# A change to a kernel

A Trainium2 kernel in raw Bass. Each change is traced through the code before it is run; then its result is given, and at the end why.

## The inputs

From the reference program:

~~~python
kernel_name = 'mk_seq_preln_d1_jaxref_r4_292138'
_drawn_inputs = setup_inputs
def setup_inputs(seed: int=0):
    np.random.seed(seed)
    _w = jnp.asarray
    def _L0_attn_setup():
        import jax, jax.numpy as jnp
        import numpy as np
        DIM = 256
        N_HEADS = 16
        HEAD_DIM = DIM // N_HEADS
        D_LATENT = 64
        B, T = (1, 1024)
        key = jax.random.key(seed)
        ks = jax.random.split(key, 6)
        s = 0.02
        return {'x': jax.random.normal(ks[0], (B, T, DIM), dtype=jnp.float32), 'W_DKV': jax.random.normal(ks[1], (DIM, D_LATENT), dtype=jnp.float32) * s, 'W_UK': jax.random.normal(ks[2], (D_LATENT, DIM), dtype=jnp.float32) * s, 'W_UV': jax.random.normal(ks[3], (D_LATENT, DIM), dtype=jnp.float32) * s, 'W_UQ': jax.random.normal(ks[4], (DIM, DIM), dtype=jnp.float32) * s, 'W_O': jax.random.normal(ks[5], (DIM, DIM), dtype=jnp.float32) * s}
    _L0_attn_in = _L0_attn_setup()
    def _L0_ffn_setup():
        import jax, jax.numpy as jnp
        import numpy as np
        D_MODEL = 256
        D_FF = 512
        NUM_EXPERTS = 8
        TOP_K = 2
        BATCH, SEQ = (2, 512)
        key = jax.random.key(seed)
        ks = jax.random.split(key, 5)
        s = 0.02
        x = jax.random.normal(ks[0], (BATCH, SEQ, D_MODEL), jnp.float32)
        Wr = jax.random.normal(ks[1], (D_MODEL, NUM_EXPERTS), jnp.float32) * s
        temp = jnp.ones((1,), jnp.float32)
        W1 = jax.random.normal(ks[2], (NUM_EXPERTS, D_MODEL, 2 * D_FF), jnp.float32) * s
        b1 = jnp.zeros((NUM_EXPERTS, 2 * D_FF), jnp.float32)
        W2 = jax.random.normal(ks[3], (NUM_EXPERTS, D_FF, D_MODEL), jnp.float32) * s
        b2 = jnp.zeros((NUM_EXPERTS, D_MODEL), jnp.float32)
        return {'x': x, 'Wr': Wr, 'temp': temp, 'W1': W1, 'b1': b1, 'W2': W2, 'b2': b2}
    _L0_ffn_in = _L0_ffn_setup()
    _d = {'L0_attn_x': _L0_attn_in['x'], 'L0_attn_W_DKV': _L0_attn_in['W_DKV'], 'L0_attn_W_UK': _L0_attn_in['W_UK'], 'L0_attn_W_UV': _L0_attn_in['W_UV'], 'L0_attn_W_UQ': _L0_attn_in['W_UQ'], 'L0_attn_W_O': _L0_attn_in['W_O'], 'L0_ffn_Wr': _L0_ffn_in['Wr'], 'L0_ffn_temp': _L0_ffn_in['temp'], 'L0_ffn_W1': _L0_ffn_in['W1'], 'L0_ffn_b1': _L0_ffn_in['b1'], 'L0_ffn_W2': _L0_ffn_in['W2'], 'L0_ffn_b2': _L0_ffn_in['b2']}
    _x0 = _d['L0_attn_x']
    _d['L0_attn_x'] = jax.random.normal(jax.random.fold_in(jax.random.key(seed), 1), (4, 1024, 256), dtype=_x0.dtype)
    del _x0
    return _d
def setup_inputs(seed=0):
    import zlib
    import numpy as np
    out = dict(_drawn_inputs(seed))
    spreads = {'L0_ffn_b1': (0.0, 0.8), 'L0_ffn_b2': (0.0, 0.8)}
    factors = {'L0_attn_W_DKV': 8.0,
     'L0_attn_W_UK': 8.0,
     'L0_attn_W_UV': 8.0,
     'L0_attn_W_UQ': 8.0,
     'L0_attn_W_O': 8.0,
     'L0_ffn_W1': 3.029,
     'L0_ffn_W2': 3.007}
    for name, (base, spread) in spreads.items():
        noise = np.random.default_rng([zlib.crc32(name.encode()), seed]).standard_normal(out[name].shape)
        drawn = base * np.exp(spread * noise) if base else spread * noise
        out[name] = jnp.asarray(drawn.astype(out[name].dtype))
    for name, factor in factors.items():
        out[name] = (out[name] * factor).astype(out[name].dtype)
    return out
~~~

## The kernel

This version passes the check below. Parts that the changes do not touch are left out, as marked.

~~~python
import math
from contextlib import ExitStack
import concourse.bass as bass
from concourse import mybir
F32 = mybir.dt.float32
F32R = mybir.dt.float32r
BF16 = mybir.dt.bfloat16
I32 = mybir.dt.int32
ALU = mybir.AluOpType
ACT = mybir.ActivationFunctionType
AX = mybir.AxisListType
P = 128
BATCH, SEQ, D = 4, 1024, 256
NTOK = BATCH * SEQ
DC = D // P
# ... lines 16 to 18 left out
NQUAD = BATCH * HEADS // QUAD
# ... lines 20 to 50 left out
def project_phase(nc, block, life, dram, stacks, room, x, w_dkv, w_uk, w_uv, w_uq):
    with ExitStack() as ctx:
# ... lines 53 to 56 left out
        def sem(name):
            return life.enter_context(nc.semaphore(name))
# ... lines 59 to 62 left out
        wuq = sb("a_wuq", [P, DC, D])
        wuk = sb("a_wuk", [LAT, D])
        wuq_rh = sb("a_wuq_rh", [P, DC, D])
        wuk_rh = sb("a_wuk_rh", [LAT, D])
        wuv = sb("a_wuv", [LAT, D])
        x_in = pair(sb, "a_x", [P, TPC, D])
# ... lines 69 to 75 left out
        xn = pair(sb, "a_xn", [P, TPC, D])
# ... lines 77 to 80 left out
        v_out = pair(sb, "a_v", [P, TPC, D])
# ... lines 82 to 117 left out
        def _(sp):
# ... lines 119 to 146 left out
            for n in range(NCHUNK):
                step(n)
                if n == STACKS_AT:
                    stored(NCHUNK // BATCH)
# ... lines 151 to 200 left out
        def _(act):
            def turned(n, c):
                act.wait_ge(xT_ps_ok, n + 1)
                nc.scalar.activation(xnT[c][:].rearrange("p c n -> p (c n)"), tv_ps[:], ACT.Copy).then_inc(xnT_ok, 1)
            def first(n, c, s):
                act.wait_ge(qk_ps_ok[s], n + 1)
                act.wait_ge(part_out[s][c], (rounds(n, c) + 1) * 16)
                nc.scalar.activation(part[s][c][:, :, (0, 2)[s], :], qk_ps[s][:], ACT.Copy).then_inc(part1_ok[s], 1)
            def second(n, c, s):
                act.wait_ge(rest_ok[s], n + 2)
                nc.scalar.activation(part[s][c][:, :, 1, :], rest[s][c][:], ACT.Copy).then_inc(part2_ok[s], 1)
            def leave_v(n, c):
                act.wait_ge(v_ps_ok, n + 1)
                act.wait_ge(v_st[c], (rounds(n, c) + 1) * 16)
                nc.scalar.activation(v_out[c][:].rearrange("p t d -> p (t d)"), tv_ps[:], ACT.Copy).then_inc(v_ok, 1)
# ... lines 216 to 272 left out
        def _(pe):
# ... lines 274 to 282 left out
            def step(n, c, left):
# ... lines 284 to 306 left out
                for t in range(TPC):
                    last = nc.tensor.matmul(tv_ps[:, t * D:(t + 1) * D], ckvT[:, t * P:(t + 1) * P], wuv[:],
# ... lines 309 to 330 left out
class Stacks:
# ... lines 332 to 347 left out
    def load(self, sp, g):
# ... lines 349 to 358 left out
        sp.dma_start(self.v[g % 2][:], self.dram["v"].rearrange("(b t p) d -> b p t d", b=BATCH, p=P)[
# ... lines 360 to 375 left out
W_COLS = W1_COLS + FC * D
# ... lines 377 to 439 left out
def attention_phase(nc, block, life, dram, stacks, projected, room, banks, route, weights):
# ... lines 441 to 460 left out
    def sem(name):
        return life.enter_context(nc.semaphore(name))
# ... lines 463 to 488 left out
    route.follow(place["turn", NQUAD - 1] % NM, prob_sc_ok, prob_ok, pv_ok, max_done, rows_ok, v_aug_ok, acc_out,
# ... lines 490 to 493 left out
    def _(sp):
# ... lines 495 to 505 left out
        for g in range(NQUAD + 2):
# ... lines 507 to 518 left out
            if g == NQUAD - 1:
                route.sync_first(sp)
            if g == NQUAD:
                route.sync_second(sp)
            if g >= 2:
                store(g - 2)
            if g in (8, 12, NQUAD - 1):
                route.denominators(sp, (8, 12, NQUAD - 1).index(g))
            if g in (11, 14):
                route.store_inverse(sp, (11, 14).index(g))
            if g == NQUAD:
                route.sync_third(sp)
# ... lines 531 to 533 left out
    def _(pool):
# ... lines 535 to 545 left out
        route.constants(pool)
        for unit in range(TOTAL):
# ... lines 548 to 551 left out
            if unit == ROOT_AT:
                route.inverse_root(pool)
            if unit in SCATTER_AT:
                n = SCATTER_AT.index(unit)
                route.first_scatter(pool, (2 * n, 2 * n + 1))
# ... lines 557 to 563 left out
    def _(dve):
# ... lines 565 to 586 left out
        for unit in range(TOTAL):
            g = unit // UNITS
            if unit in INVERT_AT:
                route.invert(dve, INVERT_AT.index(unit))
# ... lines 591 to 606 left out
    def _(act):
        def acc_copy(g, half):
# ... lines 609 to 611 left out
            nc.scalar.activation(ctx_out[g % 2][:, half * HALF:(half + 1) * HALF], acc_ps[:],
                                 ACT.Copy).then_inc(acc_out[half], 1)
        def rows_copy(g):
# ... lines 615 to 617 left out
            nc.scalar.activation(max_rows[g % 2][:], turned_ps(g), ACT.Copy).then_inc(rows_ok, 1)
        for unit in range(-LEAD, TOTAL):
# ... lines 620 to 628 left out
            if unit == POWER_AT:
                route.exponent(act, 0)
# ... lines 631 to 639 left out
    def _(pe):
# ... lines 641 to 703 left out
        for unit in range(TOTAL + LEAD + LAG):
            if turned_at(unit) is not None:
                max_rows_transposed(turned_at(unit))
            for n in range(unit * QUAD, (unit + 1) * QUAD):
# ... lines 708 to 711 left out
                if TOTAL <= unit < TOTAL + LEAD:
                    route.between(pe, n - TOTAL * QUAD)
# ... lines 714 to 716 left out
BT = SEQ // P
REGION = NTOK + P
ROW_W, ROW_ID, ROW = D, D + 1, D + 2
# ... lines 720 to 742 left out
class Route:
    def __init__(self, nc, life, early, freed, low, bias, banks, dram, x, w_o, w_r, temp, b_dram, weights, loaded,
                 second_row, out):
        def sem(name):
            return life.enter_context(nc.semaphore(name))
# ... lines 748 to 753 left out
        self.wo = freed("c_wo", [P, DC, D])
# ... lines 755 to 757 left out
        self.selectors = weights.raw[:, W_STAGES, 1, 0:BT * D].rearrange("p (t n) -> p t n", t=BT)
        self.x2 = [freed("c_x2_0", [P, BT, D])]
        self.scale = freed("c_scale", [P, DC, SEQ])
        self.x2.append(freed("c_x2_1", [P, BT, D]))
# ... lines 762 to 764 left out
        self.first_row = [early("c_first_row0", [P, BT, ROW]), low("c_first_row1", [P, BT, ROW])]
        self.second_row = [low("c_second_row0", [P, BT, ROW]), second_row]
# ... lines 767 to 805 left out
        self.second_weight = two(early, "r_second_weight", [P, BT])
        self.chosen = early("r_chosen", [P, EXPERTS, BT], BF16)
        self.before = early("r_before", [P, P], BF16)
# ... lines 809 to 841 left out
        self.step = sem("c_step")
# ... lines 843 to 849 left out
        self.copy_ok = sem("c_copy_ok")
# ... lines 851 to 858 left out
        self.first_in_slot = two(sem, "r_first_in_slot")
        self.second_in_slot = sem("r_second_in_slot")
        self.second_ok = sem("r_second_ok")
# ... lines 862 to 864 left out
        self.tables_ok = sem("r_tables_ok")
# ... lines 866 to 892 left out
    def heads_of(self, b):
        return self.heads[:] if b < BATCH - 1 else self.last_heads
    def load_heads(self, sp, b):
        if 0 < b < BATCH - 1:
            sp.wait_ge(self.proj_ok, b * PAIRS)
        context = self.dram["ctx"].rearrange("g (q s) n -> s (g q) n", s=2)[0]
        sp.dma_start(self.heads_of(b), context[b * D:(b + 1) * D, :].rearrange("(c p) n -> p c n", p=P)).then_inc(
# ... lines 900 to 938 left out
    def sync(self, sp):
# ... lines 940 to 947 left out
        sp.dma_start(self.out[NTOK:OUT_ROWS, :], pad_row[:, 0:D]).then_inc(self.spare_st, 16)
# ... lines 949 to 951 left out
        sp.wait_ge(self.second_in_slot, 16 * BT * 2)
# ... lines 953 to 959 left out
        for e in range(EXPERTS):
            first = sp.value_load(self.pad_slot[0:1, e:e + 1], min_val=0, max_val=EXPERTS * REGION - P)
            sp.dma_start(dram["rows"][bass.ds(first, P), :], pad_row[:]).then_inc(self.spare_st, 16)
    def rows_written(self, eng, batches):
        for p in range(2):
            eng.wait_ge(self.first_in_slot[p], 16 * BT * ((batches + 1 - p) // 2))
        eng.wait_ge(self.second_in_slot, 16 * BT * batches)
    def pads_written(self, eng):
        eng.wait_ge(self.spare_st, 16 * (2 + EXPERTS))
    def tokens_written(self, eng):
        for p in range(2):
            eng.wait_ge(self.x2_st[p], 16 * BATCH // 2)
    def constants(self, pool):
        nc = self.nc
        for tile, value in ((self.ident, 0.0), (self.before, 1.0), (self.ones, 1.0), (self.start, 0.0),
                            (self.ones_row, 1.0), (self.minus_half, -0.5)):
            nc.gpsimd.memset(tile[:], value).then_inc(self.zeroed, 1)
        pool.wait_ge(self.zeroed, 6)
        nc.gpsimd.affine_select(out=self.ident[:], in_=self.ident[:], compare_op=ALU.not_equal, fill=1.0, base=0,
                                pattern=[[-1, P]], channel_multiplier=1).then_inc(self.const_ok, 1)
        nc.gpsimd.affine_select(out=self.before[:], in_=self.before[:], compare_op=ALU.is_gt, fill=0.0, base=0,
                                pattern=[[1, P]], channel_multiplier=-1).then_inc(self.const_ok, 1)
        for tile, pattern, base0, by in ((self.order, [[0, BT], [-1, EXPERTS]], EXPERTS, 0),
                                         (self.token_f, [[P, BT]], 0, 1),
                                         (self.tile_index, [[1, TABLE]], 0, 0),
                                         (self.region, [[REGION, EXPERTS]], 0, 0),
                                         (self.apart[:, 0:1], [[0, 1]], -AHEAD_OF * REGION, 0),
                                         (self.apart[:, 1:SEGMENTS], [[0, EXPERTS]], REGION, 0)):
            nc.gpsimd.iota(tile[:], pattern, base=base0, channel_multiplier=by,
                           allow_small_or_imprecise_dtypes=True).then_inc(self.const_ok, 1)
    def inverse_root(self, pool):
        nc, var_eps, root, newton = self.nc, self.var_eps, self.root, self.newton
        pool.wait_ge(self.mean_var_ok, 1)
        nc.gpsimd.tensor_scalar(var_eps[:], self.mean_var[:, :, 1], EPS, None, ALU.add).then_inc(self.root_chain, 1)
        pool.wait_ge(self.root_chain, 1)
        nc.gpsimd.tensor_tensor(root[:], var_eps[:], self.minus_half[:], ALU.pow).then_inc(self.root_chain, 1)
        pool.wait_ge(self.root_chain, 2)
        nc.gpsimd.tensor_tensor(newton[:], root[:], root[:], ALU.mult).then_inc(self.root_chain, 1)
        pool.wait_ge(self.root_chain, 3)
        nc.gpsimd.tensor_tensor(newton[:], newton[:], var_eps[:], ALU.mult).then_inc(self.root_chain, 1)
        pool.wait_ge(self.root_chain, 4)
        nc.gpsimd.tensor_scalar(newton[:], newton[:], -0.5, 1.5, ALU.mult, ALU.add).then_inc(self.root_chain, 1)
        pool.wait_ge(self.root_chain, 5)
        nc.gpsimd.tensor_tensor(self.rstd[:], root[:], newton[:], ALU.mult).then_inc(self.rstd_ok, 1)
    def scatter(self, pool, b, k, row, done, these=range(BT)):
        pool.wait_ge(self.slot_ok, TOP * b + k + 1)
        for t in these:
            to = bass.IndirectOffsetOnAxis(ap=self.slot[b % 2][:, k, t:t + 1], axis=0)
            self.nc.gpsimd.indirect_dma_start(out=self.dram["rows"], out_offset=to, in_=row[:, t, :],
                                              in_offset=None).then_inc(done, 16)
    def first_scatter(self, pool, these):
        self.scatter(pool, 0, 0, self.first_row[0], self.first_in_slot[0], these)
    def gpsimd(self, pool):
        nc, pad_row = self.nc, self.pad_row
        pool.wait_ge(self.first_in_slot[0], 16 * BT)
        nc.gpsimd.tensor_copy(self.first_row[0][:, :, ROW_W], self.second_weight[0][:]).then_inc(self.second_ok, 1)
        pool.wait_ge(self.second_ok, 1)
        self.scatter(pool, 0, 1, self.first_row[0], self.second_in_slot)
        for p in range(2):
            pool.wait_ge(self.ctx_st[p], 32 * (NQUAD // 2))
        nc.gpsimd.memset(pad_row[:], 0.0).then_inc(self.zeroed, 1)
        pool.wait_ge(self.zeroed, 7)
        nc.gpsimd.iota(pad_row[:, ROW_ID:ROW].bitcast(I32), [[0, 1]], base=NTOK,
# ... lines 1023 to 1028 stand in the diff
            nc.gpsimd.tensor_copy(second_row[:, :, ROW_ID].bitcast(I32), self.token_id[b % 2][:]).then_inc(
                self.second_ok, 1)
            pool.wait_ge(self.second_ok, 2 * b + 1)
            pool.wait_ge(self.copy_ok, b)
            self.scatter(pool, b, 1, second_row, self.second_in_slot)
    def invert(self, dve, b):
        dve.wait_ge(self.den_in_ok[b % 2], 16 * (b // 2 + 1))
        if b:
            dve.wait_ge(self.inv_den_st, 16 * b)
        self.nc.vector.reciprocal(self.inv_den[:], self.den_in[b % 2][:]).then_inc(self.inv_den_ok, 1)
    def vector(self, dve):
        nc = self.nc
        done = [0]
        top, one_hot, rank, key = self.top, self.one_hot, self.rank, self.key
        start, base, place, running = self.start, self.base, self.place, self.running
        def then(ins):
            done[0] += 1
            ins.then_inc(self.step, 1)
            dve.wait_ge(self.step, done[0])
        def wide(ap, n=EXPERTS):
            return ap.unsqueeze(2).to_broadcast([P, ap.shape[1], n])
        def scale_heads(b):
            dve.wait_ge(self.heads_in_ok, 16 * (b + 1))
            dve.wait_ge(self.scale_in_ok, 16 * DC * (b + 1))
            for k in range(SCALES):
                half = slice(k // DC * CHUNK, (k // DC + 1) * CHUNK)
                nc.vector.tensor_tensor(self.heads[:, k % DC, half], self.heads[:, k % DC, half],
                                        self.scale[:, k % DC, half], ALU.mult).then_inc(self.heads_ok, 1)
        def scale_last_heads():
            heads = self.last_heads
            dve.wait_ge(self.heads_in_ok, 16 * BATCH)
            for k in range(SCALES):
                dve.wait_ge(self.spread_ok, k + 1)
                half = slice(k // DC * CHUNK, (k // DC + 1) * CHUNK)
                nc.vector.tensor_tensor(heads[:, k % DC, half], heads[:, k % DC, half], self.wide[k][:],
                                        ALU.mult).then_inc(self.heads_ok, 1)
        def residual(b):
            x2 = self.x2[b % 2]
            dve.wait_ge(self.x_in_ok[b % 2], 16 * (b // 2 + 1))
            for t in range(PAIRS):
                dve.wait_ge(self.proj_ok, b * PAIRS + t + 1)
                rows = x2[:, 2 * t:2 * t + 2, :]
                nc.vector.tensor_tensor(rows, rows, self.project_bank(b, t)[:].rearrange("p (i d) -> p i d", i=2),
                                        ALU.add).then_inc(self.x2_ok, 1)
                if t:
                    statistics(b, t - 1)
                if b == 2 and t == 1:
                    select_heads()
                    self.invert(dve, 3)
            last = statistics(b, PAIRS - 1)
            then(last)
        def select_heads():
            dve.wait_ge(self.pv_ok, TOTAL)
            columns = self.ident[:].rearrange("p (h t) -> p t h", t=BT).unsqueeze(3)
            nc.vector.tensor_copy(self.selectors.rearrange("p t (h d) -> p t h d", d=HD),
                                  columns.to_broadcast([P, BT, HEADS, HD])).then_inc(self.selectors_ok, 1)
        def statistics(b, t):
            dve.wait_ge(self.x2_ok, b * PAIRS + t + 1)
            for i in range(2):
                last = nc.vector.bn_stats(self.stats[:, 2 * t + i, :], self.x2[b % 2][:, 2 * t + i, :])
            return last
        def moments(b):
            for t in range(BT):
                last = nc.vector.bn_aggr(self.mean_var[:, t, :], self.stats[:, t, :])
# ... lines 1093 to 1098 left out
        def first_normalise():
            x2, row = self.x2[0], self.first_row[0]
            dve.wait_ge(self.rstd_ok, 1)
            for t in range(PAIRS + 1):
                if t < PAIRS:
                    for i in (2 * t, 2 * t + 1):
                        last = nc.vector.tensor_scalar(row[:, i, 0:D], x2[:, i, :], self.mean_var[:, i, 0:1],
# ... lines 1106 to 1144 left out
        def slots(b):
            first_row, power, total, token_f = self.first_row[b % 2], self.power, self.total, self.token_f
            if b == 3:
                dve.wait_ge(self.second_in_slot, 16 * BT * 2)
            then(nc.vector.tensor_tensor(base[:], self.region[:], start[:], ALU.add))
            nc.vector.tensor_copy(first_row[:, :, ROW_ID].bitcast(I32), token_f[:])
# ... lines 1151 to 1166 left out
            nc.vector.tensor_copy(first_row[:, :, ROW_W], total[:])
            nc.vector.tensor_tensor(self.second_weight[b % 2][:], power[:], total[:], ALU.mult)
# ... lines 1169 to 1197 left out
        def tables():
# ... lines 1199 to 1203 left out
            then(nc.vector.tensor_reduce(tiles[:, 1:SEGMENTS], experts_passed.rearrange("p n e -> p e n"), AX.X,
                                         ALU.add))
            then(nc.vector.tensor_tensor(tiles[:, 2:3], tiles[:, 2:3], tiles[:, 0:1], ALU.subtract))
            then(nc.vector.tensor_tensor_scan(self.tiles_end[:], self.ones_row[:, 0:SEGMENTS], tiles[:], 0.0, ALU.mult,
                                              ALU.add))
            then(nc.vector.scalar_tensor_tensor(out=self.jump[:], in0=tiles[:], scalar=-float(P), in1=self.apart[:],
                                                op0=ALU.mult, op1=ALU.add))
            then(nc.vector.tensor_tensor(passed[:], wide(tile_index[:], SEGMENTS),
                                         self.tiles_end[:].unsqueeze(1).to_broadcast([P, TABLE, SEGMENTS]),
                                         ALU.is_ge))
            then(nc.vector.tensor_reduce(tile_f[:], passed[:], AX.X, ALU.add))
            then(nc.vector.tensor_tensor(passed[:], passed[:],
                                         self.jump[:].unsqueeze(1).to_broadcast([P, TABLE, SEGMENTS]),
                                         ALU.mult))
            then(nc.vector.tensor_reduce(self.jumped, passed[0:1], AX.X, ALU.add))
            then(nc.vector.tensor_tensor(same[:], self.row_of_tile[:], self.jumped, ALU.add))
            then(nc.vector.tensor_scalar(self.tile_row[:], same[:], float(EXPERTS * REGION), None, ALU.min))
            dve.sem_inc(self.tile_row_ok, 1)
            then(nc.vector.tensor_scalar(same[:], tile_f[0:1, :], 0.0, 2.0, ALU.is_equal, ALU.mult))
            then(nc.vector.scalar_tensor_tensor(out=same[:], in0=tile_f[0:1, :], scalar=float(SEGMENTS - 1),
                                                in1=same[:], op0=ALU.min, op1=ALU.add))
            then(nc.vector.tensor_scalar(self.tile_expert[:], same[:], -1.0, None, ALU.add))
            nc.vector.tensor_copy(self.tiles_done[:], self.tiles_end[0:1, :])
            then(nc.vector.tensor_tensor(same[:, 1:TABLE], tile_f[0:1, 1:TABLE], tile_f[0:1, 0:TABLE - 1],
                                         ALU.is_equal))
            then(nc.vector.scalar_tensor_tensor(out=same[:, 1:TABLE], in0=tile_f[0:1, 1:TABLE],
                                                scalar=float(SEGMENTS - 1), in1=same[:, 1:TABLE], op0=ALU.is_le,
                                                op1=ALU.mult))
            nc.vector.tensor_scalar(same[:, 0:1], tile_f[0:1, 0:1], 0.0, None, ALU.mult)
            then(nc.vector.tensor_scalar(same[:, 1:TABLE], same[:, 1:TABLE], 1.0, None, ALU.mult))
            nc.vector.tensor_scalar(self.fresh[:], same[:], -16.0, 16.0, ALU.mult, ALU.add).then_inc(self.tables_ok, 1)
            dve.wait_ge(self.tables_ok, 1)
        dve.wait_ge(self.const_ok, 8)
        scale_heads(0)
        residual(0)
        moments(0)
        self.invert(dve, 2)
        dve.wait_ge(self.small_in, 48)
        then(nc.vector.reciprocal(self.inv_temp[:], self.temp_in[:]))
        first_normalise()
        scale_heads(1)
        choose(0)
        slots(0)
        residual(1)
        moments(1)
        scale_heads(2)
        shift(1)
        residual(2)
        moments(2)
        scale_last_heads()
        choose(1)
        slots(1)
        filled_by_two()
        shift(2)
        residual(3)
        moments(3)
        shift(3)
        choose(2)
        slots(2)
        full_tiles()
        choose(3)
        slots(3)
        pad_slots()
        tables()
# ... lines 1268 to 1277 stand in the diff
            nc.scalar.activation(self.second_row[b == 1][:, :, 0:D], self.first_row[b % 2][:, :, 0:D],
                                 ACT.Copy).then_inc(self.copy_ok, 1)
        def root(b):
            act.wait_ge(self.inv_var_ok, b)
            nc.scalar.activation(self.root[:], self.inv_var[:], ACT.Sqrt).then_inc(self.root_ok, 1)
        def normalise(b, evacuated):
            act.wait_ge(self.shift_ok, b)
            if b >= 2:
                act.wait_ge(self.first_in_slot[b % 2], 16 * BT * (b // 2))
                if b == 2:
                    act.wait_ge(self.second_in_slot, 16 * BT)
            for i in range(BT):
                last = nc.scalar.activation(self.first_row[b % 2][:, i, 0:D], self.x2[b % 2][:, i, :], ACT.Identity,
                                            bias=self.shift[:, i:i + 1], scale=self.rstd[:, i:i + 1])
                if i % 2:
                    last.then_inc(self.xn_ok, 1)
                    if i >= 3 and evacuated:
                        evacuate(b, i // 2 - 1)
            if evacuated:
                evacuate(b, PAIRS - 1)
        def evacuate(b, t):
            act.wait_ge(self.xnT_ps_ok, b * PAIRS + t + 1)
            nc.scalar.activation(self.xnT[t % 2][:].rearrange("p t c n -> p (t c n)"), self.turn_bank(b, t)[:],
                                 ACT.Copy).then_inc(self.xnT_ok, 1)
        act.wait_ge(self.pv_ok, TOTAL)
        root(1)
        normalise(1, True)
        self.exponent(act, 1)
        root(2)
        copy(1)
        normalise(2, True)
        root(3)
        normalise(3, False)
        self.exponent(act, 2)
        for t in range(PAIRS):
            evacuate(3, t)
        copy(2)
        self.exponent(act, 3)
    def narrow_bank(self, kind, b, t):
        return self.ring[NARROW.index((kind, b, t)) % len(self.ring)]
    def project_bank(self, b, t):
        return self.narrow_bank("project", b, t) if b < 2 else self.wide[t]
    def turn_bank(self, b, t):
        return self.turn_ps[t % 2] if b else self.narrow_bank("turn", 0, t)
    def narrow_free(self, pe, item):
        n = NARROW.index(item) - len(self.ring)
        if n >= 0:
            kind, b, t = NARROW[n]
            pe.wait_ge(self.x2_ok if kind == "project" else self.xnT_ok, b * PAIRS + t + 1)
    def project(self, pe, b, t):
        if b == 0 and t == 0:
            pe.wait_ge(self.small_in, 48)
        pe.wait_ge(self.heads_ok, b * SCALES + (2 * t * P // CHUNK + 1) * DC)
        if b < 2:
            self.narrow_free(pe, ("project", b, t))
        else:
            pe.wait_ge(self.x2_ok, (b - 1) * PAIRS + (t + 1 if b > 2 else PAIRS))
        for i in range(2):
            for c in range(DC):
                last = self.nc.tensor.matmul(self.project_bank(b, t)[:, i * D:(i + 1) * D],
                                             self.heads_of(b)[:, c, (2 * t + i) * P:(2 * t + i + 1) * P],
                                             self.wo[:, c, :], start=(c == 0), stop=(c == DC - 1))
        last.then_inc(self.proj_ok, 1)
    def turn(self, pe, b, t):
# ... lines 1342 to 1346 left out
        for i in range(2):
            for c in range(DC):
                last = self.nc.tensor.transpose(self.turn_bank(b, t)[:, (i * DC + c) * P:(i * DC + c + 1) * P],
                                                self.first_row[b % 2][:, 2 * t + i, c * P:(c + 1) * P],
# ... lines 1351 to 1382 left out
    def spread_inverse(self, pe, k):
        c = k % DC
        if k == 0:
            pe.wait_ge(self.selectors_ok, 1)
            pe.wait_ge(self.inv_den_ok, BATCH)
# ... lines 1388 to 1422 left out
def expert_phase(nc, block, life, route, weights, dram, room, banks, bias, loaded, out):
    def sb(name, shape, dt=F32):
        return room(name, shape, dt)
    def sem(name):
        return life.enter_context(nc.semaphore(name))
    ident, tile_expert, tile_row = route.ident, route.tile_expert, route.tile_row
    U, B = SLOT_UNROLL, ROW_BUFS
    LOOPS = (SLOT_TILES - SLOT_LEAD) // U
    rows = [sb(f"e_rows{n}", [P, ROW]) for n in range(B)]
    rowsT = [[sb(f"e_rowsT_{part}{n}", [P, D], F32R) for n in range(2)] for part in ("hi", "lo")]
    g_sum = [sb(f"e_g_sum{n}", [P, FF]) for n in range(2)]
    gate = [sb(f"e_gate{n}", [P, FF]) for n in range(2)]
    hidden = [sb(f"e_hidden{n}", [P, FF]) for n in range(2)]
    hiddenT = [[sb(f"e_hiddenT_{part}{n}", [P, FF], F32R) for n in range(2)] for part in ("hi", "lo")]
    token = [sb(f"e_token{n}", [P, 1], I32) for n in range(B)]
    y = [sb(f"e_y{n}", [P, D]) for n in range(B)]
    rowsT_ps = banks[0][:, 0:D]
    hiddenT_ps = banks[1]
    a_ps, g_ps = banks[2:4], banks[4:6]
    y_ps = [bank[:, 0:D] for bank in banks[6:8]]
    rows_ok = [sem(f"e_rows_ok{n}") for n in range(B)]
    rowsT_ps_ok = sem("e_rowsT_ps_ok")
    rowsT_hi_ok = sem("e_rowsT_hi_ok")
    rowsT_ok = sem("e_rowsT_ok")
    g_ok = sem("e_g_ok")
    a_ok = sem("e_a_ok")
    g_sum_ok = sem("e_g_sum_ok")
    a_sum_ok = sem("e_a_sum_ok")
    y_sum_ok = sem("e_y_sum_ok")
    gate_ok = sem("e_gate_ok")
    hidden_ok = sem("e_hidden_ok")
    hiddenT_ps_ok = sem("e_hiddenT_ps_ok")
    hiddenT_hi_ok = sem("e_hiddenT_hi_ok")
    hiddenT_ok = sem("e_hiddenT_ok")
    y_ps_ok = sem("e_y_ps_ok")
    y_ok = sem("e_y_ok")
    turn = sem("e_turn")
    added = [sem(f"e_added{n}") for n in range(2)]
    landed = sem("e_landed")
    load_turn = sem("e_load_turn")
    w1_ready = sem("e_w1_ready")
    w2_ready = sem("e_w2_ready")
    def steps(eng, step):
        for n in range(SLOT_LEAD):
            step(n, n, n)
        with eng.Fori(0, LOOPS) as it:
            for t in range(SLOT_LEAD, SLOT_LEAD + U):
                step(it * U + t, t, None)
        for n in range(SLOT_TILES, SLOT_TILES + 3):
            step(n, n, n)
    def cycle(n, c, back=0, of=B):
        if isinstance(n, int):
            return (n - back) // of
        return (n - c) // of + (c - back) // of
    def entry(table, n):
        return table[0:1, n:n + 1] if isinstance(n, int) else table[0:1, bass.ds(n, 1)]
    @block.sync
    def _(sp):
        def done(e):
            n = e - W_RING + 1
            return sp.value_load(route.tiles_done[0:1, n:n + 1], min_val=0, max_val=SLOT_TILES)
        sp.sem_inc(landed, 1)
        sp.wait_ge(weights.split_ok, EXPERTS * PIECES)
        sp.sem_inc(w1_ready, W_STAGES)
        sp.sem_inc(w2_ready, W_STAGES)
        route.rows_written(sp, BATCH - 1)
        sp.sem_inc(landed, 1)
        route.store_pads(sp)
        for layer in range(2):
            weights.load_parts(sp, W_STAGES, layer)
# ... lines 1493 to 1498 stand in the diff
        sp.sem_inc(w2_ready, 1)
        for e in range(W_RING, EXPERTS):
            sp.wait_ge(a_ok, done(e) + 1)
            weights.load_parts(sp, e, 0)
            if e == EXPERTS - 1:
                sp.wait_ge(y_ps_ok, done(W_RING) + 1)
                weights.load_parts(sp, W_RING, 1)
            sp.wait_ge(weights.parts_in[0], 32 * (e - W_RING + 2))
            sp.sem_inc(w1_ready, 1)
        for e in range(W_RING, EXPERTS):
            if e > W_RING:
                sp.wait_ge(y_ps_ok, done(e) + 1)
                weights.load_parts(sp, e, 1)
            sp.wait_ge(weights.parts_in[1], 32 * (e - W_RING + 2))
            sp.sem_inc(w2_ready, 1)
    @block.gpsimd
    def _(pool):
        def add(n, c):
            looped = not isinstance(n, int)
            if looped or n >= 3:
                fresh = pool.value_load(entry(route.fresh, n), min_val=0, max_val=16)
            pool.wait_ge(y_ok, n + 1 + B)
            pool.sem_inc(turn, 1)
            if looped or n >= 2:
                pool.wait_ge(added[c % 2], cycle(n, c, 0, 2) * 16)
                pool.sem_inc(turn, 1)
            if looped or n >= 3:
                pool.wait_ge(added[(c - 1) % 2], cycle(n, c, 1, 2) * 16 + fresh)
                pool.sem_inc(turn, 1)
            elif n >= 1:
                pool.wait_ge(added[(n - 1) % 2], 16)
                pool.sem_inc(turn, 1)
            nc.gpsimd.indirect_dma_start(
                out=out, out_offset=bass.IndirectOffsetOnAxis(ap=token[c % B][:], axis=0), in_=y[c % B][:],
                in_offset=None, compute_op=ALU.add).then_inc(added[c % 2], 16)
        pool.wait_ge(route.tables_ok, 1)
        route.tokens_written(pool)
        route.pads_written(pool)
        for n in range(SLOT_LEAD):
            add(n, n)
        with pool.Fori(0, LOOPS) as it:
            for c in range(SLOT_LEAD, SLOT_LEAD + U):
                add(it * U + c, c)
        for n in range(2):
            pool.wait_ge(added[n], (SLOT_TILES - n + 1) // 2 * 16)
    @block.vector
    def _(dve):
        dve.sem_inc(y_ok, B)
        dve.wait_ge(loaded, 16 * 2 * EXPERTS)
        def rows_rest(n, c):
            dve.wait_ge(rowsT_hi_ok, n + 1)
            nc.vector.tensor_tensor(rowsT[1][c % 2][:], rowsT_ps, rowsT[0][c % 2][:].bitcast(F32),
                                    ALU.subtract).then_inc(rowsT_ok, 1)
        kept = {}
        def expert_of(n, c):
            if c not in kept:
                kept[c] = dve.value_load(entry(tile_expert, n), min_val=0, max_val=EXPERTS - 1)
            return kept[c]
        def bias_of(expert, layer, first, width):
            return bias[layer][:, bass.ds(expert, 1), first:first + width].rearrange("p e n -> p (e n)")
        def gated(n, c):
            expert = expert_of(n, c)
            dve.wait_ge(g_ok, n + 1)
            nc.vector.tensor_tensor(g_sum[c % 2][:], g_ps[c % 2][:], bias_of(expert, 0, FF, FF),
# ... lines 1563 to 1565 left out
                                    ALU.add).then_inc(a_sum_ok, 1)
            dve.wait_ge(a_sum_ok, n + 1)
            dve.wait_ge(gate_ok, n + 1)
            nc.vector.tensor_tensor(hidden[c % 2][:], hidden[c % 2][:], gate[c % 2][:],
                                    ALU.mult).then_inc(hidden_ok, 1)
        def hidden_rest(n, c):
            dve.wait_ge(hiddenT_hi_ok, n + 1)
            nc.vector.tensor_tensor(hiddenT[1][c % 2][:], hiddenT_ps[:], hiddenT[0][c % 2][:].bitcast(F32),
                                    ALU.subtract).then_inc(hiddenT_ok, 1)
        def biased(n, c):
            expert = expert_of(n, c)
            if not isinstance(n, int) or n >= B:
                dve.wait_ge(added[(c - B) % 2], (cycle(n, c, B, 2) + 1) * 16)
            nc.vector.tensor_copy(token[c % B][:], rows[c % B][:, ROW_ID:ROW].bitcast(I32))
            dve.wait_ge(y_ps_ok, n + 2)
            nc.vector.tensor_tensor(y[c % B][:], y_ps[c % 2], bias_of(expert, 1, 0, D),
                                    ALU.add).then_inc(y_sum_ok, 1)
        def step(n, c, value):
            if c == SLOT_LEAD:
                kept.clear()
            if value is None or 3 <= n < SLOT_TILES + 3:
                biased(n - 3, c - 3)
            kept.pop(c - 3, None)
            if value is None or 2 <= n < SLOT_TILES + 2:
                hidden_rest(n - 2, c - 2)
            if value is None or n + 1 < SLOT_TILES:
                rows_rest(n + 1, c + 1)
            if value is None or n < SLOT_TILES:
                gated(n, c)
        rows_rest(0, 0)
        steps(dve, step)
    @block.scalar
    def _(act):
        def level_of(n):
            return act.value_load(entry(route.tile_level, n), min_val=1, max_val=3)
        def load(n, c, level=None):
            act.wait_ge(y_ok, n + 1)
            act.wait_ge(landed, level_of(n) if level is None else level)
            act.sem_inc(load_turn, 1)
            row = act.value_load(entry(tile_row, n), min_val=0, max_val=EXPERTS * REGION)
            act.dma_start(rows[c % B][:], dram["rows"][bass.ds(row, P), :]).then_inc(rows_ok[c % B], 16)
        def rows_high(n, c):
            act.wait_ge(rowsT_ps_ok, n + 1)
            if not isinstance(n, int) or n >= 2:
                act.wait_ge(a_ok, n)
            nc.scalar.activation(rowsT[0][c % 2][:], rowsT_ps, ACT.Copy).then_inc(rowsT_hi_ok, 1)
        def silu(n, c):
            act.wait_ge(g_sum_ok, n + 1)
            nc.scalar.activation(gate[c % 2][:], g_sum[c % 2][:], ACT.Silu).then_inc(gate_ok, 1)
        def hidden_high(n, c):
            act.wait_ge(hiddenT_ps_ok, n + 1)
            if not isinstance(n, int) or n >= 2:
                act.wait_ge(y_ps_ok, n)
            nc.scalar.activation(hiddenT[0][c % 2][:], hiddenT_ps[:], ACT.Copy).then_inc(hiddenT_hi_ok, 1)
        def weighted(n, c):
            act.wait_ge(y_sum_ok, n + 1)
            nc.scalar.activation(y[c % B][:], y[c % B][:], ACT.Copy,
                                 scale=rows[c % B][:, ROW_W:ROW_W + 1]).then_inc(y_ok, 1)
        def step(n, c, value):
            if value is None or 2 <= n < SLOT_TILES + 2:
                hidden_high(n - 2, c - 2)
            if value is None or n + 1 < SLOT_TILES:
                rows_high(n + 1, c + 1)
            if value is None or 3 <= n < SLOT_TILES + 3:
# ... lines 1630 to 1637 stand in the diff
        levels = [level_of(n) for n in range(AHEAD)]
        route.rows_written(act, BATCH - 2)
        route.tokens_written(act)
        act.wait_ge(route.tile_row_ok, 1)
        for n in range(AHEAD):
            load(n, n, levels[n])
            if n == 1:
                rows_high(0, 0)
        steps(act, step)
        for n in range(SLOT_TILES, TABLE):
            act.wait_ge(rows_ok[n % B], (n // B + 1) * 16)
    @block.tensor
    def _(pe):
        def rows_turned(n, c):
            pe.wait_ge(rows_ok[c % B], (cycle(n, c) + 1) * 16)
            if not isinstance(n, int) or n >= 1:
                pe.wait_ge(rowsT_ok, n)
            for d in range(DC):
                last = nc.tensor.transpose(rowsT_ps[:, d * P:(d + 1) * P], rows[c % B][:, d * P:(d + 1) * P],
                                           ident[:])
            last.then_inc(rowsT_ps_ok, 1)
        kept = {}
        def expert_of(n, c):
            if c not in kept:
                kept[c] = pe.value_load(entry(tile_expert, n), min_val=0, max_val=EXPERTS - 1)
            return kept[c]
        def moving(slot, part, first, width):
            return weights.ring[:, bass.ds(slot, 1), part, first:first + width].rearrange("p e n -> p (e n)")
        def up(n, c, last_known, turn_next):
            expert = expert_of(n, c)
            slot = expert % W_RING
            pe.wait_ge(w1_ready, expert + 1)
            pe.wait_ge(rowsT_ok, n + 1)
            x_hi, x_lo = rowsT[0][c % 2], rowsT[1][c % 2]
            for out_ps, first, done in ((g_ps[c % 2], FF, g_ok), (a_ps[c % 2], 0, a_ok)):
                for d in range(DC):
                    at = d * 2 * FF + first
                    chunk = slice(d * P, (d + 1) * P)
                    nc.tensor.matmul(out_ps[:], x_hi[:, chunk], moving(slot, 0, at, FF), start=(d == 0), stop=False)
                    nc.tensor.matmul(out_ps[:], x_hi[:, chunk], moving(slot, 1, at, FF), start=False, stop=False)
                    last = nc.tensor.matmul(out_ps[:], x_lo[:, chunk], moving(slot, 0, at, FF), start=False,
                                            stop=(d == DC - 1))
                last.then_inc(done, 1)
                if done is g_ok and turn_next:
                    rows_turned(n + 1, c + 1)
                if done is g_ok and not last_known:
                    expert_of(n + 1, c + 1)
        def hidden_turned(n, c):
            pe.wait_ge(hidden_ok, n + 1)
            for f in range(FC):
                last = nc.tensor.transpose(hiddenT_ps[:, f * P:(f + 1) * P], hidden[c % 2][:, f * P:(f + 1) * P],
                                           ident[:])
            last.then_inc(hiddenT_ps_ok, 1)
        def down(n, c):
            expert = expert_of(n, c)
            slot = expert % W_RING
            if not isinstance(n, int) or n >= 2:
                pe.wait_ge(y_sum_ok, n - 1)
            pe.wait_ge(w2_ready, expert + 1)
            pe.wait_ge(hiddenT_ok, n + 1)
            h_hi, h_lo = hiddenT[0][c % 2], hiddenT[1][c % 2]
            for f in range(FC):
                at = W1_COLS + f * D
                chunk = slice(f * P, (f + 1) * P)
                nc.tensor.matmul(y_ps[c % 2], h_hi[:, chunk], moving(slot, 0, at, D), start=(f == 0), stop=False)
                nc.tensor.matmul(y_ps[c % 2], h_hi[:, chunk], moving(slot, 1, at, D), start=False, stop=False)
                last = nc.tensor.matmul(y_ps[c % 2], h_lo[:, chunk], moving(slot, 0, at, D), start=False,
# ... lines 1705 to 1720 left out
        pe.wait_ge(route.tables_ok, 1)
        steps(pe, step)
def build(nc, x, w_dkv, w_uk, w_uv, w_uq, w_o, w_r, temp, w1, b1, w2, b2, out):
    dram = {
        "q_parts": nc.dram_tensor("q_parts", [DC, PARTS, P, NTOK], BF16).ap(),
        "k_parts": nc.dram_tensor("k_parts", [DC, PARTS, P, NTOK], BF16).ap(),
        "v": nc.dram_tensor("v_rows", [NTOK, D], F32).ap(),
        "ctx": nc.dram_tensor("ctx_cols", [NQUAD, P, SEQ], F32).ap(),
        "den": nc.dram_tensor("ctx_dens", [BATCH * HEADS, SEQ], F32).ap(),
        "inv": nc.dram_tensor("ctx_invs", [BATCH * HEADS, SEQ], F32).ap(),
# ... lines 1731 to 1734 left out
    with ExitStack() as life:
        low = Room(nc, LOW, HIGH)
        weights = Weights(nc, life, low, dram, w1, w2)
        after = Room(nc, low.next, HIGH)
# ... lines 1739 to 1746 left out
        bias = [over_stacks("m_b1", [P, EXPERTS, 2 * FF]), over_stacks("m_b2", [P, EXPERTS, D])]
        second_row = over_stacks.beside("m_b1", "c_second_row1", [P, BT, ROW])
        early = Room(nc, end, HIGH - STACKS_BYTES)
        projected = project_phase(nc, block, life, dram, stacks, Room(nc, LOW, end), x, w_dkv, w_uk, w_uv, w_uq)
        banks = [life.enter_context(nc.psum_tensor(f"bank{n}", [P, HALF], F32)) for n in range(8)]
        route = Route(nc, life, early, freed, after, bias, banks, dram, x, w_o, w_r, temp, (b1, b2), weights,
                      loaded, second_row, out)
        attention_phase(nc, block, life, dram, stacks, projected, attention, banks, route, weights)
        assert attention.next <= end and after.next <= end
        block.sync(route.sync)
        block.gpsimd(route.gpsimd)
        block.vector(route.vector)
        block.scalar(route.scalar)
        block.tensor(route.tensor)
        room = Room(nc, upper.first["b_mask_max"], upper.first["b_v_aug0"])
        expert_phase(nc, block, life, route, weights, dram, room, banks, bias, loaded, out)
_INS = ["L0_attn_x", "L0_attn_W_DKV", "L0_attn_W_UK", "L0_attn_W_UV", "L0_attn_W_UQ", "L0_attn_W_O", "L0_ffn_Wr",
        "L0_ffn_temp", "L0_ffn_W1", "L0_ffn_b1", "L0_ffn_W2", "L0_ffn_b2"]
def kernel(**inputs):
# ... lines 1766 to 1774 left out
    args.append(nc.dram_tensor("out_dram", (OUT_ROWS, D), F32, kind="ExternalOutput").ap())
    build(nc, *args)
    r = _run(nc, [arrays], core_ids=[0])
    return r.results[0]["out_dram"][:NTOK].reshape(BATCH, SEQ, D)
~~~

## The check

Each version is built for the chip and then run in the instruction-level simulator with its race detector on. The run must end, and the outputs must be finite and agree with the reference within bounds. A version can fail by a data race, a semaphore race, a deadlock, NaN or inf, wrong values, a read of memory that it has not written, or a refusal by the build. The simulator fills memory that was never written with NaN and refuses most reads of bytes that still belong to an earlier tile. The race detector takes semaphore waits and drains, with what follows from them, as order. Queue order serves between TensorE's matmuls and transposes, except in the row-tile case below; on another engine it does not order a compute instruction's write after an earlier compute instruction's read, whatever the distance. It also counts as data races, when nothing orders them, two engines on one PSUM bank and 32-partition quadrant, reads included; two matmuls from different row tiles of one tiling mode into one bank and quadrant; and two Pool instructions in which different Q7 cores both read or both write the same 16 partitions, the cores being counted from each operand's start partition. A wait on an engine's compute instruction covers its earlier compute instructions. Most reads of SBUF or PSUM bytes last written under another tensor's name are refused, padding included.

## Change 1, to the kernel above

~~~diff
--- before.py
+++ after.py
@@ -1023,6 +1023,13 @@
                        channel_multiplier=1).then_inc(self.pad_row_ok, 1)
         for b in range(1, BATCH):
             self.scatter(pool, b, 0, self.first_row[b % 2], self.first_in_slot[b % 2])
+            if b == BATCH - 1:
+                pool.wait_ge(self.first_in_slot[1], 16 * BT * 2)
+                nc.gpsimd.tensor_copy(self.first_row[1][:, :, ROW_W], self.second_weight[1][:]).then_inc(self.second_ok,
+                                                                                                        1)
+                pool.wait_ge(self.second_ok, 2 * b)
+                self.scatter(pool, b, 1, self.first_row[1], self.second_in_slot)
+                break
             second_row = self.second_row[b == 1]
             pool.wait_ge(self.second_in_slot, 16 * BT * b)
             nc.gpsimd.tensor_copy(second_row[:, :, ROW_W], self.second_weight[b % 2][:]).then_inc(self.second_ok, 1)
@@ -1268,10 +1275,6 @@
     def exponent(self, act, b):
         act.wait_ge(self.gap_ok, b + 1)
         self.nc.scalar.activation(self.power[:], self.gap[:], ACT.Exp).then_inc(self.power_ok, 1)
-    def last_copy(self, act):
-        act.wait_ge(self.second_in_slot, 16 * BT * 3)
-        self.nc.scalar.activation(self.second_row[0][:, :, 0:D], self.first_row[1][:, :, 0:D],
-                                  ACT.Copy).then_inc(self.copy_ok, 1)
     def scalar(self, act):
         nc = self.nc
         def copy(b):
@@ -1493,6 +1496,7 @@
         route.rows_written(sp, BATCH)
         route.pads_written(sp)
         sp.sem_inc(landed, 1)
+        sp.wait_ge(route.tables_ok, 1)
         sp.wait_ge(weights.parts_in[0], 32)
         sp.sem_inc(w1_ready, 1)
         sp.wait_ge(weights.parts_in[1], 32)
@@ -1630,8 +1634,6 @@
                 weighted(n - 3, c - 3)
             if value is None or n + AHEAD < TABLE:
                 load(n + AHEAD, c + AHEAD)
-            if c == 0:
-                route.last_copy(act)
             if value is None or n < SLOT_TILES:
                 silu(n, c)
         act.wait_ge(route.level_ok, 1)
~~~

### Trace

1. The diff, hunk by hunk.
 - Hunk 1 (`Route.gpsimd`): trip b = 3 no longer uses `second_row[0]`. It waits on `first_in_slot[1]`, copies `second_weight[1]` into `first_row[1][:, :, ROW_W]`, increments `second_ok`, scatters `first_row[1]` under `second_in_slot` and breaks.
 - Hunk 2: `last_copy` is removed, with its wait on `second_in_slot` ≥ 384, its write of `second_row[0]` and its `copy_ok` increment.
 - Hunk 3 (expert SP): adds `sp.wait_ge(route.tables_ok, 1)` after the third `landed` increment.
 - Hunk 4 (expert ACT): removes the call of `last_copy` at c == 0.

2. Constants: BATCH = 4, BT = 1024 / 128 = 8, and TOP = 2, since `scatter` takes k = 0 and 1. One scatter call is 8 indirect DMAs of 16, so 128 counts.

3. Do the counts of `second_ok` fit? The copy before the loop gives 1. Trip b = 1 adds two, and its wait is 3. Trip b = 2 adds two, and its wait is 5. Trip b = 3 adds one, giving 6, and its wait is `2 * b` = 6. All these increments come from Pool instructions in order. The count is reachable and exact.

4. Is `first_in_slot[1]` ≥ `16 * BT * 2` reachable? That semaphore takes 128 from b = 1 and 128 from b = 3, so 256 is the total. Every k = 0 scatter of b = 3 has then landed, and the DMAs have finished reading `first_row[1]` before the Pool copy overwrites ROW_W. The b = 1 and b = 3 increments are themselves kept apart: `normalise(3, ...)` waits on `first_in_slot[1]` ≥ 128 before rewriting the row, and the slots of b = 3 come after. No write-after-read gap remains here.

5. Does the row hold the right content for k = 1? ROW_ID was written by `nc.vector.tensor_copy(first_row[:, :, ROW_ID].bitcast(I32), token_f[:])`, and columns 0:D by `normalise`. Only the weight differs between the two scatters, and b = 0 is already handled this way with `first_row[0]`. `second_weight[1]` is written in `slots(3)`. The `slot_ok` increments are in omitted lines. The removed text also read that tile after the same `slot_ok` ≥ 7 wait, with only a `second_in_slot` wait added, and the latter says nothing about DVE at b = 3. The copy is SBUF to SBUF on Pool, without PSUM, so it is legal.

6. Are there other accessors of the ROW_W column? PE's `turn` and ACT's `copy` touch 0:D only. DVE's earlier write of the column lies in `slots(3)`. The DMA for k = 1 issues after `second_ok` ≥ 6, so it reads the new weight. The values come out right.

7. Is `copy_ok` still consistent? `copy(1)` and `copy(2)` give 2. The waits are `copy_ok` ≥ 1 and ≥ 2, and the break skips ≥ 3. Nothing hangs.

8. Who waits on `second_in_slot`, and which increments can satisfy each wait? The increments are 128 each from b = 0, 1, 2 and 3, at k = 1.
 - 128: waited on by Pool at b = 1 before that trip's scatter, and in `normalise(2)`. Clean.
 - 256: Pool waits `16 * BT * b` = 256 at b = 2 before issuing b = 2's scatters. DVE's and SP's 256 waits can therefore be met by b = 0 and 1 only. Clean.
 - 384: the removed text waited for 384 at b = 3 on Pool before that trip's k = 1 scatter. The `break` now skips `pool.wait_ge(self.second_in_slot, 16 * BT * b)` for b = 3.
 - 512: `rows_written(sp, BATCH)`, the total. Clean.

9. Does a 384 waiter survive? Yes. SP calls `route.rows_written(sp, BATCH - 1)`, whose last line is `eng.wait_ge(self.second_in_slot, 16 * BT * batches)` with batches = 3, so 384. It means "all of b = 0, 1, 2 landed", and `sp.sem_inc(landed, 1)` follows, which lets ACT load rows of level 2.

10. Can b = 3's k = 1 scatters increment while b = 2's are still open? Pool's order is: issue the 8 DMAs of b = 2, k = 1; issue the 8 of b = 3, k = 0; wait for `first_in_slot[1]` ≥ 256; copy; wait for `second_ok`; wait for `slot_ok` ≥ 8; issue the 8 of b = 3, k = 1. None of these waits names `second_in_slot`. With seven of b = 2's DMAs landed the value is 256 + 112 = 368, and one b = 3 DMA then makes 384 with a b = 2 row tile still missing.

11. Does the wait on `first_in_slot[1]` imply the b = 2 DMAs, being later on the same queue? The Trainium skill's DMA page says that DMAs through one queue are not ordered by the queue, and that the completion semaphore is the ordering an author has. The same page does call the increment a strongly ordered write on each SDMA engine, and on SWDGE all 16 engines post it. On silicon this could make the later completion imply the earlier one. The check, however, takes semaphore waits as order, and a wait on another semaphore's DMAs carries no edge from b = 2's increments.

12. Is there another path from b = 2's completion to b = 3's issue? `slots(3)` on DVE waits for `second_in_slot` ≥ 256 only. `copy` has no wait. `normalise(3)` waits for `first_in_slot[1]`. The wait for 384 in `last_copy` is gone, and SP's own 384 wait gates `landed`, not Pool's loop. Lines 1151 to 1166 of `slots` are left out, as are other parts; no printed line supplies the edge.

13. Hunk 3: does `done(e)` read `tiles_done` safely? DVE writes it before `tables_ok` is incremented, and the new wait is for 1 with a single increment, so the read is ordered. DVE's `tables` needs nothing from SP after this point, so no cycle forms.

14. Hunk 4: with `last_copy` gone, ACT's loop no longer waits on the scatter of b = 3. Level 3 loads wait for `landed` = 3, which follows `rows_written(sp, BATCH)` at 512, and the part of that total that b = 3 adds needs no ACT copy. No deadlock arises.

15. Weighing. Data, counts and the new SP wait hold. What stands is the `second_in_slot` ≥ 384 wait on SP: b = 3's increments are no longer held behind b = 2's, so different increments can meet it. The forecast is a semaphore race on `second_in_slot`. The remaining doubt is whether the detector credits queue order between Pool DMAs.

Verdict before the run: it fails with a semaphore race (chance of passing: 20 in 100).

### Result

The version passed the check.

## Why change 1 passed

A near version failed with a data race:

~~~text
RaceCondition: Single-core race (core 0)
READ(m_tiles_done_711) without proper synchronization with prior op WRITE(m_tiles_done_711) which is DVE instruction #1788, but this READ is only synchronized with DVE instructions through #1772.
Prior Instruction I-11714 : DVE TensorCopy wait:S[c_step]>=159 out=[dt.int32@m_tiles_done_711_set:[[9, 1], [1, 9]]] in=[dt.float32@r_tiles_end_764_set:[[9, 1], [1, 9]]] 
Current Instruction I-12179 :  SP TensorLoad out=[R[SP_tmp_load_m_tiles_done_711_12178]] in=[dt.int32@m_tiles_done_711_set+1:[[9, 1], [1, 1]]] 
~~~

From that version to this one:

~~~diff
--- before.py
+++ after.py
@@ -1497,4 +1497,5 @@
         route.pads_written(sp)
         sp.sem_inc(landed, 1)
+        sp.wait_ge(route.tables_ok, 1)
         sp.wait_ge(weights.parts_in[0], 32)
         sp.sem_inc(w1_ready, 1)
~~~

The easiest break was SP's read of `tiles_done`. In the kernel before the change it was protected indirectly: PE passes `pe.wait_ge(route.tables_ok, 1)` before `steps`; ACT's `rows_high(1, 1)` at c == 0 follows PE's second `rowsT_ps_ok`; then `last_copy` raises `copy_ok` to 3, Pool issues the last scatter, and SP meets `second_in_slot` ≥ 512. Removing `last_copy` cuts that chain. The near version lacks only `sp.wait_ge(route.tables_ok, 1)`, and its message names the SP TensorLoad of `m_tiles_done_711` against the DVE TensorCopy. The added wait closes it: `tables_ok` is incremented by a later DVE compute instruction, and the check's rule is that a wait on an engine's compute instruction covers its earlier compute instructions.

The 384 count on `second_in_slot` passed as well. The increments of b = 3 are safe if they are ordered after SP's wait or after the increments that it counted; the printed parts do not show which order the check found. Pool issues the b = 2, k = 1 scatters before the b = 3, k = 0 ones, then waits `first_in_slot[1]` ≥ 256, which needs all of the latter. The Trainium skill's DMA page gives an order for this queue on silicon: on SWDGE all 16 engines post, and each increment is strongly ordered after that SDMA engine's earlier writes. No message isolates this point, and nothing was run on a chip.

The trace in hindsight. Step 11 was decisive: "a wait on another semaphore's DMAs carries no edge from b = 2's increments". The trace assumed this about the checker. The rule "A wait on an engine's compute instruction covers its earlier compute instructions" does not settle it, since the scatters are DMAs; the step had itself just set out the strong ordering of SWDGE increments. The line `pool.wait_ge(self.first_in_slot[1], 16 * BT * 2)` waits on DMAs issued after the b = 2 scatters, so by that strong ordering it may replace the skipped 384 wait on silicon. On that reading step 10's case, a b = 3 DMA counted while one of b = 2 is still open, cannot occur there. Whether the check uses this order or one in the omitted lines is not shown. Step 15's semaphore race is refuted by the run itself: the passing version does not have it.

Step 13 closed the new SP wait correctly, but neither it nor step 14 asked why that wait had become necessary. Step 14 followed the removed `last_copy` only for deadlock, and it misnamed its wait: `last_copy` waited for 384, which is the scatters through b = 2, while the loads of level 3 still wait on those of b = 3 through `landed`. Tracing `copy_ok` back through `rows_high` and PE's `tables_ok` wait would have shown the lost order.

To carry over. When a block that waits and increments is removed, follow its semaphore to every later read it indirectly ordered. Before calling a shared DMA count racy, check whether the increments that the wait did not count are ordered after the wait or after the increments that it counted.
